# Rebalancing the attention long convolution between TensorE and VectorE, with the expert-gate projection repacked and moved later on TensorE

A Trainium2 kernel in raw Bass, reviewed for correctness before it was run.

## The reference

~~~python
import numpy as np
import jax
import jax.numpy as jnp
def _softmax(x, axis=-1):
    return jax.nn.softmax(x, axis=axis)
def _gelu(x):
    return jax.nn.gelu(x, approximate=True)
def _silu(x):
    return jax.nn.silu(x)
def _sigmoid(x):
    return jax.nn.sigmoid(x)
def _layernorm(x, axis=-1, eps=1e-05):
    m = jnp.mean(x, axis=axis, keepdims=True)
    v = jnp.var(x, axis=axis, keepdims=True)
    return (x - m) / jnp.sqrt(v + eps)
def _scatter_add(tgt, idx, src, axis=0):
    return tgt.at[idx].add(src)
def _segment_sum(src, seg, n):
    return jax.ops.segment_sum(src, seg, n)
kernel_name = 'mk_vit_tower_d1_tok_img768_r4_b8002a'
def setup_inputs(seed: int=0):
    np.random.seed(seed)
    _w = jnp.asarray
    def _rec_inputs():
        import jax
        import jax.numpy as jnp
        _rk = jax.random.key(seed)
        x = -0.00016672 + 0.999947 * jax.random.normal(jax.random.fold_in(_rk, 1), (32, 3, 96, 96), jnp.float32)
        return x
    x = _rec_inputs()
    def _L0_tok_setup():
        import jax, jax.numpy as jnp
        import numpy as np
        B, C, H, Wd = (64, 3, 96, 96)
        PH = PW = 16
        NH, NW = (H // PH, Wd // PW)
        NP = NH * NW
        PD = C * PH * PW
        ED = 192
        EPS = 1e-05
        def layernorm(x, g, b):
            mu = jnp.mean(x, axis=-1, keepdims=True)
            var = jnp.mean(jnp.square(x - mu), axis=-1, keepdims=True)
            return (x - mu) * jax.lax.rsqrt(var + EPS) * g + b
        key = jax.random.key(seed)
        ks = jax.random.split(key, 6)
        return {'x': jax.random.normal(ks[0], (B, C, H, Wd), dtype=jnp.float32), 'ln1_g': jnp.ones((PD,), jnp.float32), 'ln1_b': jnp.zeros((PD,), jnp.float32), 'W': jax.random.normal(ks[1], (PD, ED), dtype=jnp.float32) * 0.02, 'b': jnp.zeros((ED,), jnp.float32), 'ln2_g': jnp.ones((ED,), jnp.float32), 'ln2_b': jnp.zeros((ED,), jnp.float32), 'cls_token': jax.random.normal(ks[2], (ED,), dtype=jnp.float32), 'pos_embed': jax.random.normal(ks[3], (1, NP + 1, ED), dtype=jnp.float32) * 0.02}
    _L0_tok_all = _L0_tok_setup()
    _L0_tok_in = {k: v for k, v in _L0_tok_all.items() if k in ('ln1_g', 'ln1_b', 'W', 'b', 'ln2_g', 'ln2_b', 'cls_token', 'pos_embed')}
    del _L0_tok_all
    def _L0_attn_setup():
        import jax, jax.numpy as jnp
        import numpy as np
        D = 192
        ORDER = 2
        K = 3
        MAXLEN = 512
        def _fft_conv(h, x, Bp):
            L = x.shape[-1]
            n = 2 * L
            h_f = jnp.fft.rfft(h, n=n, norm='forward')
            x_f = jnp.fft.rfft(x, n=n)
            y = jnp.fft.irfft(h_f * x_f, n=n, norm='forward')[..., :L]
            return y + x * Bp
        key = jax.random.key(seed)
        ks = jax.random.split(key, 8)
        Bsz, L = (4, 512)
        C = D * (ORDER + 1)
        u = jax.random.normal(ks[0], (Bsz, L, D), jnp.float32)
        W_lin = jax.random.normal(ks[1], (C, D), jnp.float32) / np.float32(np.sqrt(D))
        b_lin = jnp.zeros((C,), jnp.float32)
        conv_w = jax.random.normal(ks[2], (C, 1, K), jnp.float32) / np.float32(np.sqrt(K))
        conv_b = jnp.zeros((C,), jnp.float32)
        W_out = jax.random.normal(ks[3], (D, D), jnp.float32) / np.float32(np.sqrt(D))
        b_out = jnp.zeros((D,), jnp.float32)
        h_param = jax.random.normal(ks[4], (ORDER, D, MAXLEN), jnp.float32)
        win_b = jnp.zeros((1, D, 1), jnp.float32)
        min_decay = np.log(0.01) / 1.5
        max_decay = np.log(0.01) / 0.3
        alphas = jnp.linspace(min_decay, max_decay, D, dtype=jnp.float32)[None, :, None]
        Bmat = jax.random.normal(ks[5], (ORDER, 1, D, 1), jnp.float32)
        return dict(u=u, W_lin=W_lin, b_lin=b_lin, conv_w=conv_w, conv_b=conv_b, W_out=W_out, b_out=b_out, h_param=h_param, win_b=win_b, alphas=alphas, Bmat=Bmat)
    _L0_attn_all = _L0_attn_setup()
    _L0_attn_in = {k: v for k, v in _L0_attn_all.items() if k in ('W_lin', 'b_lin', 'conv_w', 'conv_b', 'W_out', 'b_out', 'h_param', 'win_b', 'alphas', 'Bmat')}
    del _L0_attn_all
    def _L0_ffn_setup():
        import jax, jax.numpy as jnp
        import numpy as np
        D = 192
        I = 768
        E = 8
        K = 2
        LIMIT = 10.0
        VOCAB = 8192
        def _expert(xf, W1, W2, W3):
            gate = jnp.minimum(xf @ W1, LIMIT)
            up = jnp.clip(xf @ W3, -LIMIT, LIMIT)
            return jax.nn.silu(gate) * up @ W2
        key = jax.random.key(seed)
        ks = jax.random.split(key, 10)
        s = 0.02
        return {'x': jax.random.normal(ks[0], (1, 512, D), dtype=jnp.float32), 'input_ids': jax.random.randint(ks[1], (1, 512), 0, VOCAB, dtype=jnp.int64), 'gate_w': jax.random.normal(ks[2], (D, E), dtype=jnp.float32) * s, 'gate_bias': jnp.zeros((E,), dtype=jnp.float32), 'w1': jax.random.normal(ks[3], (E, D, I), dtype=jnp.float32) * s, 'w2': jax.random.normal(ks[4], (E, I, D), dtype=jnp.float32) * s, 'w3': jax.random.normal(ks[5], (E, D, I), dtype=jnp.float32) * s, 'w1s': jax.random.normal(ks[6], (D, I), dtype=jnp.float32) * s, 'w2s': jax.random.normal(ks[7], (I, D), dtype=jnp.float32) * s, 'w3s': jax.random.normal(ks[8], (D, I), dtype=jnp.float32) * s}
    _L0_ffn_all = _L0_ffn_setup()
    _L0_ffn_in = {k: v for k, v in _L0_ffn_all.items() if k in ('input_ids', 'gate_w', 'gate_bias', 'w1', 'w2', 'w3', 'w1s', 'w2s', 'w3s')}
    del _L0_ffn_all
    return {'x': x, 'L0_tok_ln1_g': _L0_tok_in['ln1_g'], 'L0_tok_ln1_b': _L0_tok_in['ln1_b'], 'L0_tok_W': _L0_tok_in['W'], 'L0_tok_b': _L0_tok_in['b'], 'L0_tok_ln2_g': _L0_tok_in['ln2_g'], 'L0_tok_ln2_b': _L0_tok_in['ln2_b'], 'L0_tok_cls_token': _L0_tok_in['cls_token'], 'L0_tok_pos_embed': _L0_tok_in['pos_embed'], 'L0_attn_W_lin': _L0_attn_in['W_lin'], 'L0_attn_b_lin': _L0_attn_in['b_lin'], 'L0_attn_conv_w': _L0_attn_in['conv_w'], 'L0_attn_conv_b': _L0_attn_in['conv_b'], 'L0_attn_W_out': _L0_attn_in['W_out'], 'L0_attn_b_out': _L0_attn_in['b_out'], 'L0_attn_h_param': _L0_attn_in['h_param'], 'L0_attn_win_b': _L0_attn_in['win_b'], 'L0_attn_alphas': _L0_attn_in['alphas'], 'L0_attn_Bmat': _L0_attn_in['Bmat'], 'L0_ffn_input_ids': _L0_ffn_in['input_ids'], 'L0_ffn_gate_w': _L0_ffn_in['gate_w'], 'L0_ffn_gate_bias': _L0_ffn_in['gate_bias'], 'L0_ffn_w1': _L0_ffn_in['w1'], 'L0_ffn_w2': _L0_ffn_in['w2'], 'L0_ffn_w3': _L0_ffn_in['w3'], 'L0_ffn_w1s': _L0_ffn_in['w1s'], 'L0_ffn_w2s': _L0_ffn_in['w2s'], 'L0_ffn_w3s': _L0_ffn_in['w3s']}
def reference(x, L0_tok_ln1_g, L0_tok_ln1_b, L0_tok_W, L0_tok_b, L0_tok_ln2_g, L0_tok_ln2_b, L0_tok_cls_token, L0_tok_pos_embed, L0_attn_W_lin, L0_attn_b_lin, L0_attn_conv_w, L0_attn_conv_b, L0_attn_W_out, L0_attn_b_out, L0_attn_h_param, L0_attn_win_b, L0_attn_alphas, L0_attn_Bmat, L0_ffn_input_ids, L0_ffn_gate_w, L0_ffn_gate_bias, L0_ffn_w1, L0_ffn_w2, L0_ffn_w3, L0_ffn_w1s, L0_ffn_w2s, L0_ffn_w3s):
    import jax
    import jax.numpy as jnp
    def _L0_tok_ref(x, ln1_g, ln1_b, W, b, ln2_g, ln2_b, cls_token, pos_embed):
        import jax, jax.numpy as jnp
        import numpy as np
        B, C, H, Wd = (64, 3, 96, 96)
        PH = PW = 16
        NH, NW = (H // PH, Wd // PW)
        NP = NH * NW
        PD = C * PH * PW
        ED = 192
        EPS = 1e-05
        def layernorm(x, g, b):
            mu = jnp.mean(x, axis=-1, keepdims=True)
            var = jnp.mean(jnp.square(x - mu), axis=-1, keepdims=True)
            return (x - mu) * jax.lax.rsqrt(var + EPS) * g + b
        bsz = x.shape[0]
        p = x.reshape(bsz, C, NH, PH, NW, PW)
        p = p.transpose(0, 2, 4, 3, 5, 1).reshape(bsz, NP, PD)
        out = layernorm(p, ln1_g, ln1_b)
        out = jnp.einsum('bnp,pe->bne', out, W) + b
        out = layernorm(out, ln2_g, ln2_b)
        cls = jnp.broadcast_to(cls_token, (bsz, 1, ED))
        out = jnp.concatenate([cls, out], axis=1)
        out = out + pos_embed
        return out
    def _L0_attn_ref(u, W_lin, b_lin, conv_w, conv_b, W_out, b_out, h_param, win_b, alphas, Bmat):
        import jax, jax.numpy as jnp
        import numpy as np
        D = 192
        ORDER = 2
        K = 3
        MAXLEN = 512
        def _fft_conv(h, x, Bp):
            L = x.shape[-1]
            n = 2 * L
            h_f = jnp.fft.rfft(h, n=n, norm='forward')
            x_f = jnp.fft.rfft(x, n=n)
            y = jnp.fft.irfft(h_f * x_f, n=n, norm='forward')[..., :L]
            return y + x * Bp
        Bsz, L, d = u.shape
        z = (u @ W_lin.T + b_lin).transpose(0, 2, 1)
        z = jax.lax.conv_general_dilated(z, conv_w, window_strides=(1,), padding=[(K - 1, K - 1)], feature_group_count=z.shape[1], dimension_numbers=('NCH', 'OIH', 'NCH'))[..., :L] + conv_b[None, :, None]
        xs = [z[:, i * d:(i + 1) * d] for i in range(ORDER)]
        v = z[:, ORDER * d:] + u.transpose(0, 2, 1)
        t = jnp.linspace(0.0, 1.0, MAXLEN, dtype=u.dtype)[None, None, :L]
        h = h_param[:, :, :L] * (jnp.exp(alphas * t) + win_b)
        h = h / jnp.sum(jnp.abs(h), axis=-2, keepdims=True)
        for i in range(ORDER):
            v = v + jax.nn.softmax(xs[i], axis=1) * _fft_conv(h[i][None], v, Bmat[i])
        v = v.transpose(0, 2, 1)
        return v + v @ W_out.T + b_out
    def _L0_ffn_ref(x, input_ids, gate_w, gate_bias, w1, w2, w3, w1s, w2s, w3s):
        import jax, jax.numpy as jnp
        import numpy as np
        D = 192
        I = 768
        E = 8
        K = 2
        LIMIT = 10.0
        VOCAB = 8192
        def _expert(xf, W1, W2, W3):
            gate = jnp.minimum(xf @ W1, LIMIT)
            up = jnp.clip(xf @ W3, -LIMIT, LIMIT)
            return jax.nn.silu(gate) * up @ W2
        B, T, _ = x.shape
        flat = x.reshape(-1, D)
        N = flat.shape[0]
        scores = jnp.sqrt(jax.nn.softplus(flat @ gate_w))
        routed_scores = scores + gate_bias
        _, indices = jax.lax.top_k(routed_scores, K)
        weights = jnp.take_along_axis(scores, indices, axis=1)
        weights = weights / jnp.clip(weights.sum(axis=-1, keepdims=True), 1e-06)
        combine = jnp.zeros((N, E), dtype=weights.dtype)
        combine = combine.at[jnp.arange(N)[:, None], indices].add(weights)
        y = _expert(flat, w1s, w2s, w3s)
        gate_h = jnp.minimum(jnp.einsum('td,edi->eti', flat, w1), LIMIT)
        up_h = jnp.clip(jnp.einsum('td,edi->eti', flat, w3), -LIMIT, LIMIT)
        h = jax.nn.silu(gate_h) * up_h
        out_e = jnp.einsum('eti,eid->etd', h, w2)
        routed = jnp.einsum('etd,te->td', out_e, combine)
        return (y + routed).reshape(B, T, D)
    h = _L0_tok_ref(x, L0_tok_ln1_g, L0_tok_ln1_b, L0_tok_W, L0_tok_b, L0_tok_ln2_g, L0_tok_ln2_b, L0_tok_cls_token, L0_tok_pos_embed)
    h = h + _L0_attn_ref(_layernorm(h, axis=-1), L0_attn_W_lin, L0_attn_b_lin, L0_attn_conv_w, L0_attn_conv_b, L0_attn_W_out, L0_attn_b_out, L0_attn_h_param, L0_attn_win_b, L0_attn_alphas, L0_attn_Bmat)
    h = h + _L0_ffn_ref(_layernorm(h, axis=-1), L0_ffn_input_ids, L0_ffn_gate_w, L0_ffn_gate_bias, L0_ffn_w1, L0_ffn_w2, L0_ffn_w3, L0_ffn_w1s, L0_ffn_w2s, L0_ffn_w3s)
    return h
_drawn_inputs = setup_inputs
def setup_inputs(seed=0):
    import zlib
    import numpy as np
    out = dict(_drawn_inputs(seed))
    spreads = {'L0_tok_ln1_g': (1.0, 0.2),
     'L0_tok_ln1_b': (0.0, 0.1),
     'L0_tok_b': (0.0, 0.1),
     'L0_tok_ln2_g': (1.0, 0.2),
     'L0_tok_ln2_b': (0.0, 0.1),
     'L0_attn_b_lin': (0.0, 0.1),
     'L0_attn_conv_b': (0.0, 0.1),
     'L0_attn_b_out': (0.0, 0.1),
     'L0_attn_win_b': (0.0, 0.8),
     'L0_ffn_gate_bias': (0.0, 0.8)}
    factors = {'L0_tok_pos_embed': 2.95,
     'L0_attn_h_param': 8.0,
     'L0_attn_alphas': 8.0,
     'L0_ffn_gate_w': 8.0,
     'L0_ffn_w1': 8.0,
     'L0_ffn_w2': 8.0,
     'L0_ffn_w3': 8.0,
     'L0_ffn_w1s': 7.273,
     'L0_ffn_w2s': 7.224,
     'L0_ffn_w3s': 7.214}
    for name, (base, spread) in spreads.items():
        noise = np.random.default_rng([zlib.crc32(name.encode()), seed]).standard_normal(out[name].shape)
        drawn = base * np.exp(spread * noise) if base else spread * noise
        out[name] = jnp.asarray(drawn.astype(out[name].dtype))
    for name, factor in factors.items():
        out[name] = (out[name] * factor).astype(out[name].dtype)
    return out
~~~

## The kernel before

This version passed the check below.

Parts that the change does not touch are left out, as marked.

~~~python
from contextlib import ExitStack
import concourse.bass as bass
from concourse import mybir
ALU = mybir.AluOpType
ACT = mybir.ActivationFunctionType
F32 = mybir.dt.float32
F16 = mybir.dt.float16
I32 = mybir.dt.int32
AX = mybir.AxisListType
P = 128
B = 32
HB = 2
BH = B // HB
L = 37
LT = P // BH
TH = -(-L // LT)
LP = TH * LT
TILES = HB * TH
COLS = LP * BH
REAL = L * BH
PD = 768
FC = PD // P
D = 192
DT = D - P
ORDER = 2
PE_LAGS = (4, 9)
CB = REAL // 2
E = 8
I = 768
IC = I // P
EPS = 1e-5
LIMIT = 10.0
SILU_LIMIT = 9.999546021312975
SPLIT = COLS // 2
TOPK = 2
NX = E + 1
HI = I // 2
ROUTED = (TOPK * B * L + E * (P - 1)) // P
NT = TILES + ROUTED
GROUP = 8
GROUPS = (ROUTED - 2) // GROUP
assert TILES % 2 == 0 and ROUTED == GROUP * GROUPS + 2
ROW = 4 * P
XW = ROW // 2 + 1
SLOT = 6 * I + 2 * IC * D
W2_AT = 6 * I
CHUNKS = 3
CHUNK = 2 * I
RING = 3
KEPT = 7
TURNED = 4
C_BLIN, C_TAP, C_CONVB, C_ALPHA, C_WINB, C_BMAT = 0, 3, 12, 15, 16, 17
NCH = C_BMAT + ORDER
T_REAL, T_DOWN = 0, TILES
T_FULL, T_TILE = T_DOWN + TILES * E, T_DOWN + TILES * E + TILES
T_ID = T_TILE + ROUTED
T_PAD = T_ID + TILES
NTAB = T_PAD + ROUTED
def build(nc, xtok, pos, ident, steps, w_in, g1, b1, rows, cls, wlin_m, wlin_t, chan_m, chan_t,
          hp_m, hp_t, wout_m, wout_t, gate_m, gate_t, gate_b, tables, upper, w1, w3, w2, out):
    with ExitStack() as ctx:
        def sb(name, shape, dt=F32):
            return ctx.enter_context(nc.sbuf_tensor(name, shape, dt))
        def sem(name):
            return ctx.enter_context(nc.semaphore(name))
        ps = ctx.enter_context(nc.psum_tensor("ps", [P, 8, 512], F32))
        ps_tok = ps[:, 0:6, :].rearrange("p (a b) (h n) -> p a (b h) n", a=HB, h=2)
        ps_flat = ps[:, :, :].rearrange("p b n -> p (b n)")
        def psum16(bank, n):
            return ps[:, bank, 0:n // 2].bitcast(F16)
        def cut(tensor, dt=F32):
            at = [0]
# ... lines 73 to 84 left out
                names = "abcd"[:len(shape)]
                return view.rearrange(f"p ({' '.join(names)}) -> p {' '.join(names)}", **dict(zip(names, shape)))
            return take
        id_sb = sb("id_sb", [P, P])
        id16 = sb("id16", [P, P], F16)
        ones = sb("ones", [P, P])
        y_at = sb("y_at", [P, 4, 1], I32)
        g1_sb = sb("g1_sb", [P, FC])
        b1_sb = sb("b1_sb", [P, FC])
        rows_sb = sb("rows_sb", [P, 4, D])
        cls_sb = sb("cls_sb", [BH, D])
        chan = [sb("chan_m_sb", [P, NCH]), sb("chan_t_sb", [P, NCH])]
        hp = [sb("hp_m_sb", [P, ORDER, L]), sb("hp_t_sb", [P, ORDER, L])]
        habs = [sb("habs_m", [P, ORDER, L]), sb("habs_t", [P, ORDER, L])]
        win = [sb("win_m", [P, L]), sb("win_t", [P, L])]
        hrec = sb("hrec", [P, ORDER, L])
        h0 = [sb("h0_m", [P, ORDER]), sb("h0_t", [P, ORDER])]
        step_sb = sb("step_sb", [P, L])
        gate = [sb("gate_m_sb", [P, E]), sb("gate_t_sb", [P, E])]
        gateb_sb = sb("gateb_sb", [P, E])
        stat = sb("stat", [P, TILES, 2, 6])
        mv = sb("mv", [P, TILES, 2])
        std = sb("std", [P, TILES])
        rstd = sb("rstd", [P, TILES])
        h_tok = sb("h_tok", [P, TILES, D])
        u_tok = sb("u_tok", [P, TILES, D])
        mx = sb("mx", [P, ORDER, TILES])
        sums = sb("sums", [P, ORDER, TILES])
        gs = sb("gs", [P, 14, TILES * E])
        gr = sb("gr", [P, 4, TILES])
        tab = sb("tab", [P, NTAB])
        upper_sb = sb("upper_sb", [P, P])
        run = sb("run", [P, TILES + 1, E])
        tiles_of = sb("tiles_of", [P, E])
        first_tile = sb("first_tile", [P, E + 1])
        counts = sb("counts", [P, 2, TILES * E])
        scratch = sb("scratch", [P, ROUTED * E])
# ... lines 122 to 129 left out
        LATE = 3
# ... lines 131 to 144 left out
        BLANK_IN = NX - LATE - 2
# ... lines 146 to 153 left out
        POS_AT = FC * (2 * D + P)
# ... lines 155 to 158 left out
        wout = [take(D), take(D)]
        diag = [take(2, PE_LAGS[0], P)]
        diag.append(cut(front)(2, PE_LAGS[1], P))
        zs = [z, [take(HB, COLS), front[:, POS_AT:POS_AT + COLS].rearrange("p (a n) -> p a n", a=1)]]
        take = cut(front)
# ... lines 164 to 175 left out
        x_rows = nc.dram_tensor("x_rows", [ROUTED * P, XW], F32).ap()
        y_rows = nc.dram_tensor("y_rows", [(TOPK * TILES + ROUTED) * P, D], F32).ap()
        names = """s_small s_front s_out ones_set dve_c act_c pool_c wg_ready win_exp hw_ready habs_ready hsum_ready
            xf_turned xf_copied shift_ps shift_set wc_ready first_added cols_ready emb_ready emb_read var_ready std_ready utok_ready uT_ready u_ready zps_ready z_copied
            tap2_ready taps_done xT_ready exp_done rec_ready soft_ready sT_ready s_copied v_ready
            wout_ready o_ready gate_ps gexp gln gsq g1s g2s g3s pos_ready nmx_ready
            blank_set at_copied rows_cleared stats_done xhi_ready xlo_ready m_ready pre_ready pre_copied slots_ready place_ready s_scatter
            hi_split lo_split x_turned x_copied up_done silu_done clip_done h_ready hi_done lo_done h_turned ha_copied
            hb_copied down_done y_copied summed id16_set diag_ready v_base conv_ready s_turned h0_ready""".split()
        S = {n: sem(n) for n in names}
# ... lines 186 to 204 left out
        NSMALL = 16 * len(small)
        NFRONT = 16 * len(later)
        N_DMAS = (3, 3, 1)
        EARLY = (NX - LATE) * CHUNKS
        def half(hb):
            return slice(64 * hb, 64 * hb + 64)
        def weights(e, q):
# ... lines 212 to 220 left out
        def load_chunk(eng, c):
# ... lines 222 to 226 left out
            if q < 2:
                eng.dma_start(stage[:, r, 0:I], src[e, 0:P, :]).then_inc(s_w[r], 16)
                for hb in range(HB):
                    eng.dma_start(stage[half(hb), r, I:2 * I], src[e, P:D, :]).then_inc(s_w[r], 16)
            else:
                eng.dma_start(stage[:, r, 0:IC * D].rearrange("p (c n) -> p c n", c=IC),
# ... lines 233 to 277 left out
        def _(pool):
            chain = [0]
            def link(ins):
                chain[0] += 1
                ins.then_inc(pool_c, 1)
                pool.wait_ge(pool_c, chain[0])
            pool.memset(ones[:, :], 1.0).then_inc(ones_set, 1)
# ... lines 285 to 348 left out
        def _(act):
            chain = [0]
            def link(ins):
                chain[0] += 1
                ins.then_inc(act_c, 1)
                act.wait_ge(act_c, chain[0])
            act.wait_ge(s_small, NSMALL)
            for k in range(2):
                act.activation(win[k][:, :], step_sb[:, :], ACT.Exp, scale=chan[k][:, C_ALPHA:C_ALPHA + 1]).then_inc(win_exp, 1)
            done = [0]
            def split_high(n):
                for c in range(done[0], done[0] + n):
                    e, q = divmod(c, CHUNKS)
# ... lines 362 to 378 left out
            for t in range(TILES):
                for h in range(2):
                    act.wait_ge(xf_turned, 2 * t + h + 1)
                    at_least(act, emb_ready, t - TURNED + 1)
                    act.activation(xf[:, t % TURNED, h * FC // 2:(h + 1) * FC // 2, :].rearrange("p c n -> p (c n)"),
                                   ps[:, 6 + h, 0:PD // 2], ACT.Copy).then_inc(xf_copied, 1)
                if t == TH + 1:
                    sqrt(0, range(1))
            def diagonals(i):
                act.wait_ge(h0_ready, 2)
                for m in range(2):
                    for j in range(PE_LAGS[i]):
                        tap = hp[m][:, i, j:j + 1] if j else h0[m][:, i:i + 1]
                        act.activation(diag[i][:, m, j, :], id_sb[:, :], ACT.Copy, scale=tap).then_inc(diag_ready, 1)
# ... lines 393 to 398 left out
            sqrt(2)
            split_high(1)
            def copy_uT(n, m, t):
                for hb in range(HB):
                    act.wait_ge(uT_ready, 2 * n + hb + 1)
                    act.activation(m[:, hb, :], ps_flat[:, hb * 2048:hb * 2048 + COLS], ACT.Copy).then_inc(u_ready, 1)
                    act.activation(t[half(hb), 0, :], ps_flat[half(hb), hb * 2048 + 1024:hb * 2048 + 1024 + COLS], ACT.Copy).then_inc(u_ready, 1)
            copy_uT(0, u[0], u[1])
            k = 0
            for n, (part, dst) in enumerate(((0, x[0]), (1, x[1]), (2, v))):
                if n:
                    split_high(1)
                if n == 2:
                    act.wait_ge(taps_done, 2)
                z = zs[n % 2]
                for m in range(2):
                    for hb in range(HB if m == 0 else 1):
                        for s in range(2):
                            act.wait_ge(zps_ready, k + 1)
                            act.activation(z[m][:, hb, s * SPLIT:(s + 1) * SPLIT], ps[:, 5 + k % 3, 0:SPLIT], ACT.Identity,
                                           bias=chan[m][:, C_BLIN + part:C_BLIN + part + 1]).then_inc(z_copied, 1)
                            k += 1
                act.wait_ge(z_copied, k)
                for m in range(2):
                    act.activation(dst[m][:, :, :], z[m][:, :, :], ACT.Identity, bias=chan[m][:, C_CONVB + part:C_CONVB + part + 1],
                                   scale=chan[m][:, C_TAP + 3 * part + 2:C_TAP + 3 * part + 3]).then_inc(tap2_ready, 1)
            def exps(i):
                act.wait_ge(nmx_ready, i + 1)
                for t in range(TILES):
                    act.activation(x_tok[i][:, t, :], ps_tok[:, t // TH, t % TH, 0:D], ACT.Exp, bias=mx[:, i, t:t + 1],
                                   accum_out=sums[:, i, t:t + 1]).then_inc(exp_done, 1)
            def scale_rows(i):
                act.wait_ge(rec_ready, i + 1)
                for t in range(TILES):
                    act.activation(x_tok[i][:, t, :], x_tok[i][:, t, :], ACT.Copy, scale=sums[:, i, t:t + 1]).then_inc(soft_ready, 1)
            def copy_back(i):
                for r in range(4):
                    act.wait_ge(s_turned, 4 * i + r + 1)
                    to = soft[i][0][:, r, :] if r < 2 else soft[i][1][half(r - 2), 0, :]
                    src = ps_flat[:, 3072:3072 + COLS] if r < 2 else ps_flat[half(r - 2), 3072:3072 + COLS]
                    act.activation(to, src, ACT.Copy).then_inc(s_copied, 1)
            exps(0)
            split_high(2)
            scale_rows(0)
            exps(1)
            copy_back(0)
            split_high(1)
            scale_rows(1)
            copy_back(1)
            split_high((NX - LATE) * CHUNKS - done[0] - 1)
            split_high(1)
            sqrt(3)
            for hb in range(HB):
                ts = slice(hb * TH, (hb + 1) * TH)
                act.wait_ge(utok_ready, TILES + (hb + 1) * TH)
                act.activation(xr[:, ts, 0:P], u_tok[:, ts, 0:P], ACT.Copy).then_inc(xhi_ready, 1)
                for r in range(2):
                    ins = act.activation(xr[:, ts, P + r * DT:P + (r + 1) * DT], u_tok[:, ts, P:D], ACT.Copy)
                    if r:
                        ins.then_inc(xhi_ready, 1)
            copy_uT(1, u[0], u[1])
            def silu(s, hh):
                k = 2 * s + hh
                act.wait_ge(up_done, k + 1)
                at_least(act, h_ready, k - 1)
                act.activation(sg[:, hh, :], ps[:, hh, 0:HI], ACT.Silu).then_inc(silu_done, 1)
            def high(s, hh):
                k = 2 * s + hh
# ... lines 467 to 473 left out
            def copy_hb(s, par):
                act.wait_ge(h_turned, 2 * s + 2)
                at_least(act, down_done, s - 1)
                act.activation(hT[:, par, 1, :], psum16(5, 2 * HI), ACT.Copy).then_inc(hb_copied, 1)
            def tiles(s0, n, last=False):
                for i in range(n):
                    s, par = s0 + i, i % 2
# ... lines 481 to 494 left out
            for s in range(TILES):
# ... lines 496 to 502 left out
                if s < 4:
                    split_high(2)
                elif done[0] < NX * CHUNKS:
                    split_high(1)
            with act.Fori(0, GROUPS) as q:
                tiles(q * GROUP + TILES, GROUP)
            tiles(NT - 2, 2, last=True)
            copy_hb(NT - 1, 1)
        @block.vector
        def _(dve):
            chain = [0]
            def put(ins):
                chain[0] += 1
                ins.then_inc(dve_c, 1)
                return chain[0]
            def settle():
                dve.wait_ge(dve_c, chain[0])
            def link(ins):
                chain[0] += 1
                ins.then_inc(dve_c, 1)
                dve.wait_ge(dve_c, chain[0])
            def patch_stats(t):
# ... lines 525 to 562 left out
            dve.wait_ge(hsum_ready, 1)
            link(dve.reciprocal(hrec[:, :, :], ps[:, 4, 256:256 + ORDER * L].rearrange("p (o l) -> p o l", o=ORDER)))
            dve.tensor_tensor(shift[:, :], ps[:, 4, 0:D], rows_sb[:, 0, :], ALU.add).then_inc(shift_set, 1)
            dve.wait_ge(shift_set, 1)
            for k in range(2):
# ... lines 568 to 572 left out
            for hb in range(HB):
                t0 = hb * TH
                ts = slice(t0, t0 + TH)
                norm_scale(hb, 0)
                for t in range(t0, t0 + TH):
# ... lines 578 to 582 left out
            for hb in range(HB):
                t0 = hb * TH
                ts = slice(t0, t0 + TH)
                norm_scale(hb, 1)
                for t in range(t0, t0 + TH):
# ... lines 588 to 594 left out
            for hb in range(HB):
                t0 = hb * TH
                ts = slice(t0, t0 + TH)
                norm_scale(hb, 2)
                for t in range(t0, t0 + TH):
                    dve.tensor_scalar(u_tok[:, t, :], h_tok[:, t, :], mv[:, t, 0:1], rstd[:, t:t + 1], ALU.subtract, ALU.mult).then_inc(utok_ready, 1)
            dve.wait_ge(utok_ready, TILES)
            for hb in range(HB):
                ts = slice(hb * TH, (hb + 1) * TH)
                put(dve.tensor_tensor(h_tok[:, ts, :], h_tok[:, ts, :], rows_sb[:, 3:4, :].to_broadcast([P, TH, D]), ALU.add))
            settle()
            def row_max(i):
                dve.wait_ge(xT_ready, i + 1)
                link(dve.tensor_reduce(mx[:, i, :].rearrange("p (h t) -> p h t", h=HB), ps_tok[:, :, 0:TH, 0:D], AX.X, ALU.max))
                dve.tensor_scalar(mx[:, i, :], mx[:, i, :], -1.0, None, ALU.mult).then_inc(nmx_ready, 1)
            def row_scale(i):
                dve.wait_ge(exp_done, TILES * (i + 1))
                dve.reciprocal(sums[:, i, :], sums[:, i, :]).then_inc(rec_ready, 1)
            for n, (part, dst) in enumerate(((0, x[0]), (1, x[1]), (2, v))):
# ... lines 614 to 616 left out
                for back in (1, 2):
                    for m in range(2):
                        o = back * BH
                        tap = chan[m][:, C_TAP + 3 * part + 2 - back:C_TAP + 3 * part + 3 - back]
                        if back == 2:
                            dve.wait_ge(dve_c, done[m])
                        ins = dve.scalar_tensor_tensor(out=dst[m][:, :, o:], in0=z[m][:, :, 0:COLS - o], scalar=tap,
                                                       in1=dst[m][:, :, o:], op0=ALU.mult, op1=ALU.add)
                        if back == 1:
                            done[m] = put(ins)
                        else:
                            ins.then_inc(taps_done, 1)
                dve.wait_ge(taps_done, 2 * n + 2)
                if part == 1:
                    row_max(0)
                if part == 2:
                    for m in range(2):
                        dve.tensor_tensor(v[m][:, :, :], v[m][:, :, :], u[m][:, :, :], ALU.add).then_inc(v_base, 1)
            dve.wait_ge(v_base, 2)
            between = {PE_LAGS[0] + 4: lambda: row_scale(0), PE_LAGS[0] + 8: lambda: row_max(1),
                       PE_LAGS[0] + 13: lambda: row_scale(1)}
            for i in range(ORDER):
                first = PE_LAGS[i]
                done = [put(dve.memset(y[m][:, :, 0:first * BH], 0.0)) for m in range(2)]
                for j in range(first, L):
                    o = j * BH
                    if i == 0 and j in between:
                        between[j]()
                    for m in range(2):
                        dve.wait_ge(dve_c, done[m])
                        if j == first:
                            ins = dve.tensor_scalar(y[m][:, :, o:REAL], v[m][:, :, 0:REAL - o], hp[m][:, i, j:j + 1], None, ALU.mult)
                        else:
                            ins = dve.scalar_tensor_tensor(out=y[m][:, :, o:REAL], in0=v[m][:, :, 0:REAL - o], scalar=hp[m][:, i, j:j + 1],
                                                           in1=y[m][:, :, o:REAL], op0=ALU.mult, op1=ALU.add)
                        done[m] = put(ins)
                dve.wait_ge(conv_ready, i + 1)
                dve.wait_ge(s_copied, 4 * (i + 1))
                for m in range(2):
                    n = HB if m == 0 else 1
                    both = y[m][:, :, 0:REAL].rearrange("p h (b c) -> p h b c", b=2)
                    dve.wait_ge(dve_c, done[m])
                    done[m] = put(dve.tensor_tensor(both, both, ps[:, 4 * m:4 * m + 2 * n, 0:CB].rearrange("p (h b) c -> p h b c", h=n), ALU.add))
                for m in range(2):
                    dve.wait_ge(dve_c, done[m])
# ... lines 662 to 666 left out
            for hb in range(HB):
                t0 = hb * TH
                ts = slice(t0, t0 + TH)
                dve.wait_ge(o_ready, (hb + 1) * TH)
                link(dve.tensor_tensor(h_tok[:, ts, :], h_tok[:, ts, :], ps_tok[:, hb, 0:TH, 0:D], ALU.add))
                norm_stats(h_tok, hb)
            for hb in range(HB):
                t0 = hb * TH
                norm_scale(hb, 3)
                for t in range(t0, t0 + TH):
                    dve.tensor_scalar(u_tok[:, t, :], h_tok[:, t, :], mv[:, t, 0:1], rstd[:, t:t + 1], ALU.subtract, ALU.mult).then_inc(utok_ready, 1)
            for hb in range(HB):
                ts = slice(hb * TH, (hb + 1) * TH)
                dve.wait_ge(xhi_ready, 2 * (hb + 1))
                dve.tensor_tensor(xr[:, ts, 2 * P:3 * P], u_tok[:, ts, 0:P], xr[:, ts, 0:P], ALU.subtract).then_inc(xlo_ready, 1)
                for r in range(2):
                    ins = dve.tensor_tensor(xr[:, ts, 3 * P + r * DT:3 * P + (r + 1) * DT], u_tok[:, ts, P:D],
                                            xr[:, ts, P:P + DT], ALU.subtract)
                    if r:
                        ins.then_inc(xlo_ready, 1)
            dve.wait_ge(gate_ps, 1)
            G = gs
            link(dve.tensor_copy(G[:, 6, :].rearrange("p (h n) -> p h n", h=HB), ps[:, 4:6, 0:TH * E]))
            link(dve.tensor_scalar(G[:, 7, :], G[:, 6, :], -1.0, None, ALU.mult))
            dve.tensor_tensor(G[:, 0, :], G[:, 6, :], G[:, 7, :], ALU.max).then_inc(g1s, 1)
            dve.wait_ge(gexp, 1)
            dve.tensor_scalar(G[:, 2, :], G[:, 1, :], 1.0, None, ALU.add).then_inc(g2s, 1)
            dve.wait_ge(g2s, 1)
            link(dve.tensor_scalar(G[:, 8, :], G[:, 2, :], 1.0, None, ALU.subtract))
            link(dve.tensor_scalar(G[:, 9, :], G[:, 8, :], 0.0, None, ALU.is_equal))
            link(dve.tensor_tensor(G[:, 8, :], G[:, 8, :], G[:, 9, :], ALU.add))
            link(dve.reciprocal(G[:, 8, :], G[:, 8, :]))
            link(dve.tensor_tensor(G[:, 8, :], G[:, 8, :], G[:, 1, :], ALU.mult))
            dve.wait_ge(gln, 1)
            link(dve.tensor_tensor(G[:, 3, :], G[:, 3, :], G[:, 9, :], ALU.max))
            link(dve.tensor_tensor(G[:, 3, :], G[:, 3, :], G[:, 8, :], ALU.mult))
            dve.scalar_tensor_tensor(out=G[:, 4, :], in0=G[:, 6, :], scalar=0.0, in1=G[:, 3, :], op0=ALU.max, op1=ALU.add).then_inc(g3s, 1)
            def v3(k):
                return G[:, k, :].rearrange("p (t e) -> p t e", e=E)
            def over(k):
                return gr[:, k, :].rearrange("p (t a) -> p t a", a=1).to_broadcast([P, TILES, E])
# ... lines 708 to 723 left out
            def copy_counts():
                dve.wait_ge(pre_ready, 1)
                dve.tensor_copy(counts[:, :, :], ps[:, 7, 0:2 * TILES * E].rearrange("p (k n) -> p k n", k=2)).then_inc(pre_copied, 1)
                dve.wait_ge(pre_copied, 1)
            def sum_counts():
# ... lines 729 to 764 left out
            def clip(s, hh):
                dve.wait_ge(up_done, 2 * s + hh + 1)
                dve.tensor_scalar(uc[:, hh, :], ps[:, 2 + hh, 0:HI], LIMIT, -LIMIT, ALU.min, ALU.max).then_inc(clip_done, 1)
            def hidden(s, hh):
                k = 2 * s + hh
# ... lines 770 to 782 left out
            def add_y(s):
                dve.wait_ge(down_done, s + 1)
                dve.tensor_tensor(h_tok[:, s, :], h_tok[:, s, :], ps[:, 7, 0:D], ALU.add).then_inc(y_copied, 1)
            def copy_y(s, par, n_stored):
                dve.wait_ge(down_done, s + 1)
                at_least(dve, s_y[par], n_stored)
                dve.tensor_copy(ybuf[:, par, :], ps[:, 7, 0:D]).then_inc(y_copied, 1)
            def activate(s, hh):
                clip(s, hh)
# ... lines 792 to 832 left out
        def _(pe):
            def mm(o, lhsT, rhs, first, last):
                return pe.matmul(o, lhsT, rhs, start=first, stop=last, skip_group_check=True)
            pe.wait_ge(s_small, NSMALL)
# ... lines 837 to 845 left out
            mm(ps[:, 4, 256:256 + ORDER * L], ones[:, :], habs[0][:, :, :].rearrange("p o l -> p (o l)"), True, False)
            mm(ps[:, 4, 256:256 + ORDER * L], ones[0:64, :], habs[1][0:64, :, :].rearrange("p o l -> p (o l)"), False, True).then_inc(hsum_ready, 1)
            def turn_patches(t):
                pe.wait_ge(s_x[t % KEPT], 16 * (t // KEPT + 1))
# ... lines 850 to 887 left out
            def project(part):
                nonlocal k
                c0 = part * D
                for m in range(2):
                    for hb in range(HB if m == 0 else 1):
                        for s in range(2):
                            if k >= 3:
                                pe.wait_ge(z_copied, k - 2)
                            cs = slice(s * SPLIT, (s + 1) * SPLIT)
                            if m == 0:
                                o = ps[:, 5 + k % 3, 0:SPLIT]
                                mm(o, wlin[0][:, c0:c0 + P], u[0][:, hb, cs], True, False)
                                last = mm(o, wlin[1][half(hb), c0:c0 + P], u[1][half(hb), 0, cs], False, True)
                            else:
                                for h in range(HB):
                                    o = ps[half(h), 5 + k % 3, 0:SPLIT]
                                    mm(o, wlin[0][:, c0 + P:c0 + D], u[0][:, h, cs], True, False)
                                    last = mm(o, wlin[1][half(h), c0 + P:c0 + D], u[1][half(h), 0, cs], False, True)
                            last.then_inc(zps_ready, 1)
                            k += 1
            def to_tokens(i):
                for t in range(TILES):
                    hb, j = divmod(t, TH)
                    cs = slice(j * P, (j + 1) * P)
                    pe.transpose(ps_tok[:, hb, j, 0:P], x[i][0][:, hb, cs], id_sb[:, :])
                    last = pe.transpose(ps_tok[:, hb, j, P:D], x[i][1][half(hb), 0, cs], id_sb[half(hb), half(hb)])
                last.then_inc(xT_ready, 1)
            def to_channels(i):
# ... lines 916 to 926 left out
            def long_conv(i):
                pe.wait_ge(diag_ready, 2 * sum(PE_LAGS[0:i + 1]))
                for a in range(3):
                    m, hb = divmod(a, HB)
                    for j in range(PE_LAGS[i]):
                        for b in range(2):
                            lo, hi = max(j * BH, b * CB), (b + 1) * CB
                            last = mm(ps[:, 2 * a + b, lo - b * CB:CB], diag[i][:, m, j, :], v[m][:, hb, lo - j * BH:hi - j * BH],
                                      j == 0, j == PE_LAGS[i] - 1)
                last.then_inc(conv_ready, 1)
            project(0)
# ... lines 938 to 944 left out
            to_tokens(1)
            to_channels(0)
            pe.wait_ge(exp_done, 2 * TILES)
            pe.wait_ge(v_base, 2)
            long_conv(0)
            to_channels(1)
            pe.wait_ge(v_ready, 2)
            long_conv(1)
            pe.wait_ge(v_ready, 4)
            pe.wait_ge(wout_ready, 3)
            for t in range(TILES):
                hb, j = divmod(t, TH)
                cs = slice(j * P, (j + 1) * P)
                mm(ps_tok[:, t // TH, t % TH, 0:D], v[0][:, hb, cs], wout[0][:, :], True, False)
                mm(ps_tok[:, t // TH, t % TH, 0:D], v[1][half(hb), 0, cs], wout[1][half(hb), :], False, True).then_inc(o_ready, 1)
            pe.wait_ge(var_ready, 8)
            transpose_u(1)
            pe.wait_ge(u_ready, 8)
            for t in range(TILES):
                hb, j = divmod(t, TH)
                cs = slice(j * P, (j + 1) * P)
                mm(ps[:, 4 + hb, j * E:(j + 1) * E], u[0][:, hb, cs], gate[0][:, :], True, False)
                last = mm(ps[:, 4 + hb, j * E:(j + 1) * E], u[1][half(hb), 0, cs], gate[1][half(hb), :], False, True)
            last.then_inc(gate_ps, 1)
            def count():
                pe.wait_ge(m_ready, 1)
                n8 = TILES * E
                mm(ps[:, 7, 0:n8], upper_sb[:, :], gs[:, 12, :], True, True)
                mm(ps[:, 7, n8:2 * n8], ones[:, :], gs[:, 12, :], True, True).then_inc(pre_ready, 1)
            def turn_x(s, rows):
                at_least(pe, x_copied, s)
                for a in range(4):
                    last = pe.transpose(psum16(6, ROW)[:, a * P:(a + 1) * P], rows[:, a * P:(a + 1) * P], id16[:, :])
                last.then_inc(x_turned, 1)
            def up(s, par, hh, place):
                pe.wait_ge(x_copied, s + 1)
                at_least(pe, h_ready, 2 * s + hh - 1)
                for n in range(2):
                    for i, (a, b) in enumerate(((0, 0), (0, 1), (2, 0), (1, 2), (3, 2))):
                        at = place + (n * 3 * I + b * I + hh * HI)
                        last = mm(ps[:, 2 * n + hh, 0:HI], xT[:, par, a, :], w16[:, bass.ds(at, HI)], i == 0, i == 4)
                last.then_inc(up_done, 1)
            def turn_h(s, hh):
# ... lines 988 to 994 left out
            def down(s, par, place):
                pe.wait_ge(ha_copied, s + 1)
                pe.wait_ge(hb_copied, s + 1)
                at_least(pe, y_copied, s)
                for c in range(IC):
                    hh, i = divmod(c, IC // 2)
                    for a, b in ((0, 0), (0, 1), (1, 0)):
                        at = place + (W2_AT + b * IC * D + c * D)
                        last = mm(ps[:, 7, 0:D], hT[:, par, hh, a * HI + i * P:a * HI + (i + 1) * P], w16[:, bass.ds(at, D)],
                                  c == 0 and a == b == 0, c == IC - 1 and a == 1)
                last.then_inc(down_done, 1)
            def place_of(s):
                return pe.value_load(place_i[0:1, bass.ds(s - TILES, 1)], min_val=0, max_val=E * SLOT)
            def turn_loaded(s, par, n):
                pe.wait_ge(s_xs[par], n)
                turn_x(s, xs[:, par, :])
            def turn_shared(s):
                pe.wait_ge(xlo_ready, 2 * (s // TH + 1))
                turn_x(s, xr[:, s, :])
            pe.wait_ge(id16_set, 1)
            turn_shared(0)
            pe.wait_ge(lo_split, CHUNKS)
            for s in range(TILES):
                up(s, s % 2, 0, 0)
                if s > 0:
                    turn_h(s - 1, 1)
                if s == 1:
                    count()
                up(s, s % 2, 1, 0)
                if s + 1 < TILES:
                    turn_shared(s + 1)
                else:
                    turn_loaded(s + 1, 0, 16)
                if s > 0:
                    if s == 1:
                        pe.wait_ge(pre_copied, 1)
                    down(s - 1, 1 - s % 2, 0)
                turn_h(s, 0)
            pe.wait_ge(place_ready, 1)
            pe.wait_ge(lo_split, NX * CHUNKS)
            def tiles(s0, n, loads, first=False, last=False):
                here = place_of(s0)
                before = 0 if first else place_of(s0 - 1)
                for i in range(n):
# ... lines 1039 to 1048 left out
                    turn_h(s, 0)
            tiles(TILES, GROUP, 1, first=True)
            with pe.Fori(1, GROUPS) as q:
                tiles(q * GROUP + TILES, GROUP, q * (GROUP // 2) + 1)
            tiles(NT - 2, 2, ROUTED // 2, last=True)
            turn_h(NT - 1, 1)
            down(NT - 1, 1, place_of(NT - 1))
def kernel(**inputs):
    import numpy as np
    import concourse.bacc as bacc
    from concourse.bass_utils import run_bass_kernel_spmd
    a = {k: np.ascontiguousarray(v) for k, v in inputs.items()}
    f32 = np.float32
    def tiles(m):
        n = m.shape[2]
        padded = np.zeros((HB, LP, BH, n), f32)
        padded[:, :m.shape[1]] = m.reshape(HB, BH, m.shape[1], n).transpose(0, 2, 1, 3)
        return padded.reshape(TILES, P, n)
    def wide(row):
        return np.ascontiguousarray(np.broadcast_to(row, (P,) + row.shape))
    def split(m):
        return np.ascontiguousarray(m[:P]), np.concatenate([m[P:], m[P:]])
    patches = a["x"].reshape(B, 3, 6, 16, 6, 16).transpose(0, 2, 4, 3, 5, 1).reshape(B, 36, PD)
    patches = np.concatenate([np.zeros((B, 1, PD), f32), patches], axis=1)
    xtok = tiles(patches)
    pos = np.zeros((LP, D), f32)
    pos[:L] = a["L0_tok_pos_embed"][0]
    chan = np.concatenate([a["L0_attn_b_lin"].reshape(3, D).T,
                           a["L0_attn_conv_w"].reshape(3, D, 3).transpose(1, 0, 2).reshape(D, 9),
                           a["L0_attn_conv_b"].reshape(3, D).T, a["L0_attn_alphas"].reshape(D, 1),
                           a["L0_attn_win_b"].reshape(D, 1), a["L0_attn_Bmat"].reshape(ORDER, D).T], axis=1)
    ins = {
        "xtok": xtok,
        "pos": pos.reshape(TH, LT, 1, D).repeat(BH, 2).reshape(TH, P, D).transpose(1, 0, 2),
        "ident": np.eye(P, dtype=f32),
        "steps": wide(np.linspace(0.0, 1.0, 512, dtype=f32)[:L]),
        "w_in": a["L0_tok_W"].reshape(FC, P, D).transpose(1, 0, 2),
        "g1": a["L0_tok_ln1_g"].reshape(FC, P).T,
        "b1": a["L0_tok_ln1_b"].reshape(FC, P).T,
        "rows": wide(np.stack([a["L0_tok_b"], a["L0_tok_ln2_g"], a["L0_tok_ln2_b"], a["L0_attn_b_out"]])),
        "cls": np.broadcast_to(a["L0_tok_cls_token"], (BH, D)),
    }
    ins["wlin_m"], ins["wlin_t"] = split(a["L0_attn_W_lin"].T)
    ins["chan_m"], ins["chan_t"] = split(chan)
    ins["hp_m"], ins["hp_t"] = split(a["L0_attn_h_param"].transpose(1, 0, 2)[:, :, :L])
    ins["wout_m"], ins["wout_t"] = split(a["L0_attn_W_out"].T)
    ins["gate_m"], ins["gate_t"] = split(a["L0_ffn_gate_w"])
    ins["gate_b"] = wide(a["L0_ffn_gate_bias"])
    table = np.zeros((P, NTAB), f32)
    where = np.arange(P)[:, None] // BH + LT * (np.arange(TILES)[None, :] % TH)
    table[:, T_REAL:T_REAL + TILES] = where < L
    table[:, T_DOWN:T_FULL] = np.tile(np.arange(E, 0, -1), TILES)
    table[:, T_FULL:T_TILE] = P * np.arange(TILES)
    table[:, T_TILE:T_ID] = np.arange(ROUTED)
    table[:, T_ID:] = np.arange(P)[:, None] + P * np.concatenate([np.arange(TILES), TOPK * TILES + np.arange(ROUTED)])
    ins["tables"] = table
    ins["upper"] = np.triu(np.ones((P, P), f32), 1)
    for n in ("w1", "w3", "w2"):
        ins[n] = np.concatenate([a["L0_ffn_" + n + "s"][None], a["L0_ffn_" + n]])
    nc = bacc.Bacc("TRN2", target_bir_lowering=False, num_devices=1)
    arrays, args = {}, []
    for name, m in ins.items():
        arrays["in_" + name] = np.ascontiguousarray(m)
        args.append(nc.dram_tensor("in_" + name, m.shape, F32, kind="ExternalInput").ap())
    args.append(nc.dram_tensor("out_0", (B, L, D), F32, kind="ExternalOutput").ap())
# ... lines 1114 to 1117 left out
~~~

## The change

The change moves two more lags of the first long convolution from VectorE to the diagonal matmuls on TensorE. It runs the softmax row steps earlier on VectorE and delays some ScalarE weight splits, so the softmax chain finishes sooner. The gate projection becomes three matmuls per pair of tiles instead of four: the two 64-row tails share one full 128-row matmul against a block-diagonal `gate_t`, and all logits land in one PSUM bank. The projection is also issued after `turn_shared(0)`, so the first transposed FFN tile is not held behind it.

~~~diff
--- before.py
+++ after.py
@@ -22,9 +22,9 @@
 FC = PD // P
 D = 192
 DT = D - P
 ORDER = 2
-PE_LAGS = (4, 9)
+PE_LAGS = (6, 9)
 CB = REAL // 2
 E = 8
 I = 768
 IC = I // P
@@ -99,9 +99,9 @@
         win = [sb("win_m", [P, L]), sb("win_t", [P, L])]
         hrec = sb("hrec", [P, ORDER, L])
         h0 = [sb("h0_m", [P, ORDER]), sb("h0_t", [P, ORDER])]
         step_sb = sb("step_sb", [P, L])
-        gate = [sb("gate_m_sb", [P, E]), sb("gate_t_sb", [P, E])]
+        gate = [sb("gate_m_sb", [P, E]), sb("gate_t_sb", [P, HB * E])]
         gateb_sb = sb("gateb_sb", [P, E])
         stat = sb("stat", [P, TILES, 2, 6])
         mv = sb("mv", [P, TILES, 2])
         std = sb("std", [P, TILES])
@@ -437,13 +437,12 @@
                     to = soft[i][0][:, r, :] if r < 2 else soft[i][1][half(r - 2), 0, :]
                     src = ps_flat[:, 3072:3072 + COLS] if r < 2 else ps_flat[half(r - 2), 3072:3072 + COLS]
                     act.activation(to, src, ACT.Copy).then_inc(s_copied, 1)
             exps(0)
-            split_high(2)
             scale_rows(0)
             exps(1)
             copy_back(0)
-            split_high(1)
+            split_high(3)
             scale_rows(1)
             copy_back(1)
             split_high((NX - LATE) * CHUNKS - done[0] - 1)
             split_high(1)
@@ -632,10 +631,9 @@
                 if part == 2:
                     for m in range(2):
                         dve.tensor_tensor(v[m][:, :, :], v[m][:, :, :], u[m][:, :, :], ALU.add).then_inc(v_base, 1)
             dve.wait_ge(v_base, 2)
-            between = {PE_LAGS[0] + 4: lambda: row_scale(0), PE_LAGS[0] + 8: lambda: row_max(1),
-                       PE_LAGS[0] + 13: lambda: row_scale(1)}
+            between = {PE_LAGS[0]: lambda: (row_scale(0), row_max(1)), PE_LAGS[0] + 6: lambda: row_scale(1)}
             for i in range(ORDER):
                 first = PE_LAGS[i]
                 done = [put(dve.memset(y[m][:, :, 0:first * BH], 0.0)) for m in range(2)]
                 for j in range(first, L):
@@ -685,9 +683,10 @@
                     if r:
                         ins.then_inc(xlo_ready, 1)
             dve.wait_ge(gate_ps, 1)
             G = gs
-            link(dve.tensor_copy(G[:, 6, :].rearrange("p (h n) -> p h n", h=HB), ps[:, 4:6, 0:TH * E]))
+            link(dve.tensor_copy(G[:, 6, :].rearrange("p (h j e) -> p j h e", h=HB, j=TH),
+                                 ps[:, 4, 0:TILES * E].rearrange("p (j h e) -> p j h e", j=TH, h=HB)))
             link(dve.tensor_scalar(G[:, 7, :], G[:, 6, :], -1.0, None, ALU.mult))
             dve.tensor_tensor(G[:, 0, :], G[:, 6, :], G[:, 7, :], ALU.max).then_inc(g1s, 1)
             dve.wait_ge(gexp, 1)
             dve.tensor_scalar(G[:, 2, :], G[:, 1, :], 1.0, None, ALU.add).then_inc(g2s, 1)
@@ -959,14 +958,8 @@
                 mm(ps_tok[:, t // TH, t % TH, 0:D], v[1][half(hb), 0, cs], wout[1][half(hb), :], False, True).then_inc(o_ready, 1)
             pe.wait_ge(var_ready, 8)
             transpose_u(1)
             pe.wait_ge(u_ready, 8)
-            for t in range(TILES):
-                hb, j = divmod(t, TH)
-                cs = slice(j * P, (j + 1) * P)
-                mm(ps[:, 4 + hb, j * E:(j + 1) * E], u[0][:, hb, cs], gate[0][:, :], True, False)
-                last = mm(ps[:, 4 + hb, j * E:(j + 1) * E], u[1][half(hb), 0, cs], gate[1][half(hb), :], False, True)
-            last.then_inc(gate_ps, 1)
             def count():
                 pe.wait_ge(m_ready, 1)
                 n8 = TILES * E
                 mm(ps[:, 7, 0:n8], upper_sb[:, :], gs[:, 12, :], True, True)
@@ -1012,8 +1005,14 @@
                 pe.wait_ge(xlo_ready, 2 * (s // TH + 1))
                 turn_x(s, xr[:, s, :])
             pe.wait_ge(id16_set, 1)
             turn_shared(0)
+            for j in range(TH):
+                cs = slice(j * P, (j + 1) * P)
+                for hb in range(HB):
+                    mm(ps[:, 4, (HB * j + hb) * E:(HB * j + hb + 1) * E], u[0][:, hb, cs], gate[0][:, :], True, False)
+                last = mm(ps[:, 4, HB * j * E:HB * (j + 1) * E], u[1][:, 0, cs], gate[1][:, :], False, True)
+            last.then_inc(gate_ps, 1)
             pe.wait_ge(lo_split, CHUNKS)
             for s in range(TILES):
                 up(s, s % 2, 0, 0)
                 if s > 0:
@@ -1091,9 +1090,12 @@
     ins["wlin_m"], ins["wlin_t"] = split(a["L0_attn_W_lin"].T)
     ins["chan_m"], ins["chan_t"] = split(chan)
     ins["hp_m"], ins["hp_t"] = split(a["L0_attn_h_param"].transpose(1, 0, 2)[:, :, :L])
     ins["wout_m"], ins["wout_t"] = split(a["L0_attn_W_out"].T)
-    ins["gate_m"], ins["gate_t"] = split(a["L0_ffn_gate_w"])
+    ins["gate_m"] = a["L0_ffn_gate_w"][:P]
+    ins["gate_t"] = np.zeros((P, HB * E), f32)
+    for hb in range(HB):
+        ins["gate_t"][64 * hb:64 * hb + 64, hb * E:(hb + 1) * E] = a["L0_ffn_gate_w"][P:]
     ins["gate_b"] = wide(a["L0_ffn_gate_bias"])
     table = np.zeros((P, NTAB), f32)
     where = np.arange(P)[:, None] // BH + LT * (np.arange(TILES)[None, :] % TH)
     table[:, T_REAL:T_REAL + TILES] = where < L
~~~

## The check

The check is the build for the chip, then a run in the instruction-level simulator with its race detector on. The run must end, and the outputs must be finite and agree with the reference within bounds. The ways it can end:

A. it passes
B. a data race: two accesses to the same memory (SBUF, PSUM or DRAM) that nothing orders, a PSUM bank conflict among them
C. a semaphore race: a wait that different increments can meet, or an increment or clear that is not ordered with a wait and can change what the wait sees
D. deadlock or hang: instructions wait on each other for ever, whether the build finds the cycle, the simulator stops, or the run times out
E. NaN or inf turns up in an output or on the way
F. wrong values: finite, but they differ from the reference by more than the check allows
G. a read of memory that was never written or still holds another tile's data, or an access out of bounds
H. the build refuses the kernel: no space, an operand or instruction that the hardware rules do not allow, or a check of the builder such as low-precision accumulation
I. the chip stops the program with an error

## The review, before the run

**Gate projection in bank 4 (least trusted).** For each `j` the code issues three matmuls:
- main `hb=0`, start=True, columns 16j..16j+7;
- main `hb=1`, start=True, columns 16j+8..16j+15;
- tail, start=False, columns 16j..16j+15.

All three write partitions 0–127 of `ps[:, 4, ...]`. The Trainium skill's "PSUM — Partial Sum Buffer" says a starting matmul clears the written bits of the whole 2 KiB bank on every quadrant it writes, not just its own columns. It also says a non-starting matmul adds where the bit is set and overwrites where it is clear.

Trace `j=0`:
- `hb=0` sets bits on columns 0–7.
- `hb=1` has start=True, so it clears the whole bank and then sets bits on columns 8–15.
- The tail finds columns 0–7 clear and overwrites them. It finds 8–15 set and adds.

The `hb=0` logits therefore keep only the last 64 of 192 channels. This repeats for all five `j`, so tiles 0–4 (batches 0–15) lose 128 channels of gate input. The old loop closed each group (`True, False`, then `False, True`) before opening the next, so it was safe. `mm` passes `skip_group_check=True`, so no group check would stop this.

The logits stay finite, but top-2 routing and combine weights are wrong for half the batch. With expert weights scaled by 8, the output error is far beyond rounding. Starting only on `hb == 0` would have been correct.

**Layout of the logits.** Column (2j+hb)·8+e is read as `"p (j h e) -> p j h e"` and stored through `"p (h j e) -> p j h e"`. The index is t = hb·5+j on both sides, 80 elements each. Safe.

**`gate_t`.** Rows 0–63 fill columns 0–7, rows 64–127 fill columns 8–15, and the rest is zero. `u[1]` is written on both halves by `copy_uT`, and PE waits `u_ready` 8. SBUF tile and input are both [128, 16]. Safe.

**Moving the gate after `turn_shared(0)`.** That call waits `xlo_ready` 2, which VectorE raises before it waits `gate_ps`. ScalarE raises `xhi_ready` before `copy_uT(1)`. No cycle. The transpose uses bank 6 and the gate bank 4, both free after `u_ready` 8. VectorE drains bank 4 with a `link` before any FFN work, so the later `turn_h` is ordered behind it. One residue: ScalarE may now copy x before the gate has read `u`, which matters only if `xT` aliases `u`. That allocation is not shown.

**Lags 6 and 9.** `diagonals` raises 12 then 18 increments. PE waits `2 * sum(PE_LAGS[0:i + 1])` = 12 then 30. VectorE zeroes 6·16 = 96 columns and starts at j=6, so lags 0–5 are on PE and 6–36 on VectorE. Each lag is covered once. `long_conv` keeps one bank per (a, b), and lag 0 covers all 296 columns before partial lags accumulate. Safe.

**`diag[0]` storage.** It grows from 1024 to 1536 floats, and the following `take(HB, COLS)` shifts by 512. The backing region is not visible. Overflow would fail at build, and overlap with a live buffer could be a race. Moderate doubt.

**`between`.** At j=6 it runs `row_scale(0)` (`exp_done` 10), then `row_max(1)` (`xT_ready` 2). At j=12 it runs `row_scale(1)` (`exp_done` 20). From what is visible, `to_tokens(1)` needs the earlier taps and `exps(0)`. `exps(1)` needs `rec_ready` 1 and `nmx_ready` 2, both already raised. No cycle found. `dve_c` values still rise in program order.

**`split_high` order.** The split is 2+1 before and 3 now, with the same total. Chunks are only delayed until after `copy_back(0)`, which relaxes overlays. Pool's code is not shown, but nothing visible in the softmax chain waits on those splits.

Chances: A 16%, B 7%, C 2%, D 3%, E 1%, F 64%, G 2%, H 5%, I 0%.

Forecast: F.

## The result

The version gave wrong values.

~~~text
output 0 (32, 37, 192): relative error 3.526e-01 (under 2e-2 is asked for); farthest at (5, 21, 57): -19.274776458740234 for 38.18309020996094
~~~

## The repair

A later version passed the same check. Against the failing version:

~~~diff
--- before.py
+++ after.py
@@ -1002,21 +1002,21 @@
                 pe.wait_ge(s_xs[par], n)
                 turn_x(s, xs[:, par, :])
             def turn_shared(s):
                 pe.wait_ge(xlo_ready, 2 * (s // TH + 1))
                 turn_x(s, xr[:, s, :])
             pe.wait_ge(id16_set, 1)
             turn_shared(0)
             for j in range(TH):
                 cs = slice(j * P, (j + 1) * P)
+                mm(ps[:, 4, HB * j * E:HB * (j + 1) * E], u[1][:, 0, cs], gate[1][:, :], True, False)
                 for hb in range(HB):
-                    mm(ps[:, 4, (HB * j + hb) * E:(HB * j + hb + 1) * E], u[0][:, hb, cs], gate[0][:, :], True, False)
-                last = mm(ps[:, 4, HB * j * E:HB * (j + 1) * E], u[1][:, 0, cs], gate[1][:, :], False, True)
+                    last = mm(ps[:, 4, (HB * j + hb) * E:(HB * j + hb + 1) * E], u[0][:, hb, cs], gate[0][:, :], False, hb == HB - 1)
             last.then_inc(gate_ps, 1)
             pe.wait_ge(lo_split, CHUNKS)
             for s in range(TILES):
                 up(s, s % 2, 0, 0)
                 if s > 0:
                     turn_h(s - 1, 1)
                 if s == 1:
                     count()
                 up(s, s % 2, 1, 0)
~~~

## Why

**The fault.** It lies in the new gate projection, in the start flags of two matmuls that share one PSUM bank:

`mm(ps[:, 4, (HB * j + hb) * E:(HB * j + hb + 1) * E], u[0][:, hb, cs], gate[0][:, :], True, False)`

`last = mm(ps[:, 4, HB * j * E:HB * (j + 1) * E], u[1][:, 0, cs], gate[1][:, :], False, True)`

The first line runs for `hb` 0 and 1, both with start=True, before the tail runs with start=False. All of them write 128 partitions of bank 4. The Trainium skill's page "PSUM — Partial Sum Buffer" states that a starting matmul clears the written bits of the whole bank on the quadrants it writes and leaves the data alone. A non-starting one then adds where the bit is set and overwrites where it is clear.

**Order of events at j = 0.**
1. `hb` 0 writes its sum over channels 0–127 to columns 0–7 and sets those bits.
2. `hb` 1 starts. It clears every bit in the bank and sets only columns 8–15.
3. The tail writes columns 0–15. Columns 8–15 are added to. Columns 0–7 have clear bits, so the `hb` 0 sum is replaced by the tail's 64-channel product alone.

The same order repeats for all five values of `j`. The five `hb` 0 tiles, batches 0–15, therefore get logits from 64 of 192 channels. The values are finite and all written, but the top-2 choice and the combine weights rest on them. The wrong experts or weights then go into the routed part of the output.

**The message.** The farthest element is (5, 21, 57). Batch 5 is below `BH` = 16, so it is in `hb` 0. Its padded row is 21·16 + 5 = 341, which is tile 2, one of the five damaged tiles. A value of -19.27 against 38.18 fits a token sent to the wrong experts rather than rounding.

**The repair.** The tail is now first, with `True, False`, over all 16 columns. It clears the bank once and sets the bits of both tiles' columns. Both `hb` matmuls follow with start=False, so each adds to bits that are set. The start at the next `j` again clears bits of earlier columns, but those sums are finished and their data stays. This cures the fault.

Moving `last =` to the `hb` matmul is needed only so that `gate_ps` is still raised by the final matmul. The stop flag `hb == HB - 1` plays no part in the values: the same page reports no observable effect of that flag.

The repair touches nothing else. `PE_LAGS = (6, 9)`, the larger `diag`, the new `between`, the moved `split_high` calls, the block-diagonal `gate_t`, the later issue point and the new readout of bank 4 all stand in the version that passed.

Another repair that the rule supports is start=True only for `hb` 0, leaving the order alone. The `hb` 1 matmul would then find its bits clear and overwrite (not run).

**Not settled.** The message gives one element, so it does not show that batches 16–31 were right. The written bits themselves were not printed; their course is taken from the rule.

## On a chip

The fault would do the same harm on a chip, and silently: the "PSUM — Partial Sum Buffer" page reports as measured on trn2 that a second start in the same bank and quadrant makes the first group's next matmul overwrite its partial sum, with no error raised. This kernel was not shown running on hardware.

## The review in hindsight

The review named the cause and chose the right letter. The deciding step was to trace the written bits through the three matmuls of one `j` instead of reading each start flag as belonging to its own columns: "`hb=1` has start=True, so it clears the whole bank and then sets bits on columns 8–15." From there it followed that only `hb` 0 loses its sum, that the loss is 128 of 192 channels, and that batches 0–15 are hit. The reported element, batch 5, lies in that half.

It also noted that with `skip_group_check=True` no group check would stop this, and none did.

Its remaining doubts, the room for `diag[0]` and a possible overlap of `xT` with `u`, concerned storage in left-out lines. The later version kept both and passed.

Its suggested fix, starting only on `hb == 0`, differs from the repair that was made and was not run.

## What to carry to other kernels

When several accumulation groups are packed into one PSUM bank, trace the written bits of the whole bank after each matmul, because a start clears them beyond its own columns. A group that still awaits a non-starting matmul must not see another start in the same bank on any quadrant it writes. If one wide matmul covers the columns and partitions of several narrow ones, one order to consider is the wide one starting and the narrow ones accumulating; check that no other group in the bank is still open at that start. Regrouping that saves matmuls deserves this check above all when the group check is turned off.
